# A change to a kernel

A Trainium2 kernel in raw Bass. Each change is traced through the code before it is run; then its result is given, and at the end why.

## The inputs

From the reference program:

~~~python
kernel_name = 'mk_adj_resnorm_d2_adj_r2_2f5a1f'
_drawn_inputs = setup_inputs
def setup_inputs(seed: int=0):
    np.random.seed(seed)
    _w = jnp.asarray
    def _rec_inputs():
        import jax
        import jax.numpy as jnp
        _gk = jax.random.key(seed)
        x = -9.806e-05 + 1 * jax.random.normal(jax.random.fold_in(_gk, 1), (4096, 64), jnp.float32)
        _a = jax.random.bernoulli(jax.random.fold_in(_gk, 2), 0.000488281, (4096, 4096))
        _a = jnp.logical_or(_a, jnp.swapaxes(_a, -1, -2))
        _a = jnp.logical_or(_a, jnp.eye(4096, dtype=bool))
        adj = _a.astype(jnp.int32)
        return (x, adj)
    x, adj = _rec_inputs()
    def _L0_gnn_setup():
        import jax, jax.numpy as jnp
        import numpy as np
        N = 4096
        D = 64
        NEG_INF = -9000000000000000.0
        LEAKY_SLOPE = 0.01
        key = jax.random.key(seed)
        k1, k2, k3 = jax.random.split(key, 3)
        h = jax.random.normal(k1, (N, D), dtype=jnp.float32)
        adj = jax.random.randint(k2, (N, N), 0, 2, dtype=jnp.int32)
        bound = float(np.sqrt(6.0 / (2 * D + 1)))
        a = jax.random.uniform(k3, (2 * D, 1), dtype=jnp.float32, minval=-bound, maxval=bound)
        return {'h': h, 'adj': adj, 'a': a}
    _L0_gnn_all = _L0_gnn_setup()
    _L0_gnn_in = {k: v for k, v in _L0_gnn_all.items() if k in ('a',)}
    del _L0_gnn_all
    def _L1_gnn_setup():
        import jax, jax.numpy as jnp
        import numpy as np
        ALPHA = 0.2
        NEG_INF = -9000000000000000.0
        key = jax.random.key(seed)
        k1, k2, k3, k4 = jax.random.split(key, 4)
        N, F_IN, F_OUT = (512, 64, 64)
        h = jax.random.normal(k1, (N, F_IN), dtype=jnp.float32)
        adj = jax.random.randint(k2, (N, N), 0, 2, dtype=jnp.int32)
        lim_W = 1.414 * np.sqrt(6.0 / (F_IN + F_OUT))
        W = jax.random.uniform(k3, (F_IN, F_OUT), minval=-lim_W, maxval=lim_W, dtype=jnp.float32)
        lim_a = 1.414 * np.sqrt(6.0 / (2 * F_OUT + 1))
        a = jax.random.uniform(k4, (2 * F_OUT, 1), minval=-lim_a, maxval=lim_a, dtype=jnp.float32)
        return {'h': h, 'adj': adj, 'W': W, 'a': a}
    _L1_gnn_all = _L1_gnn_setup()
    _L1_gnn_in = {k: v for k, v in _L1_gnn_all.items() if k in ('W', 'a')}
    del _L1_gnn_all
    return {'x': x, 'adj': adj, 'L0_gnn_a': _L0_gnn_in['a'], 'L1_gnn_W': _L1_gnn_in['W'], 'L1_gnn_a': _L1_gnn_in['a']}
def setup_inputs(seed=0):
    import zlib
    import numpy as np
    out = dict(_drawn_inputs(seed))
    spreads = {}
    factors = {}
    for name, (base, spread) in spreads.items():
        noise = np.random.default_rng([zlib.crc32(name.encode()), seed]).standard_normal(out[name].shape)
        drawn = base * np.exp(spread * noise) if base else spread * noise
        out[name] = jnp.asarray(drawn.astype(out[name].dtype))
    for name, factor in factors.items():
        out[name] = (out[name] * factor).astype(out[name].dtype)
    return out
~~~

## The kernel

This version passes the check below. Parts that the changes do not touch are left out, as marked.

~~~python
from contextlib import ExitStack
import concourse.bass as bass
from concourse import mybir
P = 128
N = 4096
F = 64
NQ = 8
TI = 4
KB = 8
NB = 4
ROWS = TI * P
HALF = N // 2
VCOLS = 1792
FD = F + 1
SPLIT = 3
WC = SPLIT * FD
SR = 4
MR = 2
SLOPE = (0.01, 0.2)
EPS = 1e-5
NO_EDGE = 0x30
EPI = (13, 17)
EARLY = 6 * NB
WEIGH_V, WEIGH_A = 6, 4
ALU = mybir.AluOpType
ACT = mybir.ActivationFunctionType
AX = mybir.AxisListType
# ... lines 28 to 30 left out
I32 = mybir.dt.int32
U32 = mybir.dt.uint32
U16 = mybir.dt.uint16
U8 = mybir.dt.uint8
I8 = mybir.dt.int8
def fast_attention(nc, x, adj, a0, w1, a1, x1_dram, out):
    with ExitStack() as ctx:
        def sb(name, shape, dt):
            return ctx.enter_context(nc.sbuf_tensor(name, shape, dt))
        def ps(name, shape, dt):
            return ctx.enter_context(nc.psum_tensor(name, shape, dt))
        def sem(name):
            return ctx.enter_context(nc.semaphore(name))
        mask_t = sb("mask_t", [P, NQ, KB, TI, P], U32)
        stage = sb("stage", [P, 2 * HALF + 2 * HALF // NB], U32)
        neg = sb("neg", [P, SR, ROWS, NB], I8)
        pos = sb("pos", [P, MR, ROWS, NB], I8)
        wmov = sb("wmov", [P, KB * NB, 2 * WC], BF16)
# ... lines 49 to 54 left out
        ident = sb("ident", [P, P], F32)
# ... lines 56 to 73 left out
        mv = sb("mv", [P, TI, 2], F32)
        def spare(q, half):
            flat = mask_t[:, q, :, :, :].rearrange("p k t i -> p (k t i)").bitcast(F32)
            return flat[:, half * NQ * TI * F:(half + 1) * NQ * TI * F].rearrange("p (t d) -> p t d", d=F)
        x_all, s_prod, d_prod = spare(NQ - 1, 0), spare(NQ - 1, 1), spare(NQ - 2, 0)
        acc = [ps(f"acc{t}", [P, 512], F32) for t in range(TI)]
        tb = ps("tb", [P, 4, P], F32)
        pg = ps("pg", [P, 512], F32)
        srcb = ps("srcb", [P, 2, 512], F32)
        x_landed = sem("x_landed")
        val_landed = sem("val_landed")
        w_landed = sem("w_landed")
        adj_landed = [sem(f"adj_landed{i}") for i in range(2)]
# ... lines 87 to 102 left out
        turned = sem("turned")
        masked = sem("masked")
# ... lines 105 to 127 left out
        mm_done = sem("mm_done")
# ... lines 129 to 132 left out
        bn_part = sem("bn_part")
        bn_done = sem("bn_done")
        elu_exp = sem("elu_exp")
        adj_v = adj.rearrange("(q t p) (h j) -> q t h p j", t=TI, p=P, h=2)
        x_v = x.rearrange("(q t p) d -> q p t d", t=TI, p=P)
        x1_v = x1_dram.rearrange("(q t p) d -> q p t d", t=TI, p=P)
        out_v = out.rearrange("(q t p) d -> q p t d", t=TI, p=P)
        adj_in = stage[:, 0:2 * HALF].bitcast(I32).rearrange("p (s j) -> p s j", s=2)
        enc = stage[:, 2 * HALF:].bitcast(F32).rearrange("p (s w) -> p s w", s=2)
        enc8 = stage[:, 2 * HALF:].bitcast(U8).rearrange("p (s w) -> p s w", s=2)
        w_early = stage[:, 0:EARLY * WC].bitcast(BF16).rearrange("p (c w) -> p c w", w=2 * WC)
        neg16 = neg[:, :, :, :].rearrange("p r i b -> p r (i b)").bitcast(U16)
        pos16 = pos[:, :, :, :].rearrange("p r i b -> p r (i b)").bitcast(U16)
        neg8 = neg[:, :, :, :].bitcast(FP8)
        pos8 = pos[:, :, :, :].bitcast(FP8)
        part = scr[:, 0, :].rearrange("p (t s c) -> p t s c", t=TI, s=2)
        num = scr[:, 1, 0:TI * FD].rearrange("p (t c) -> p t c", t=TI)
        tmp = scr[:, 1, TI * FD:2 * TI * FD].rearrange("p (t c) -> p t c", t=TI)
        zero_row, den, rden, var, rstd, mhalf = (small[:, i, :] for i in range(6))
        def weighed(layer, c0, c1):
            return (w_early if layer == 1 and c1 <= EARLY else wmov)[:, c0:c1]
        def wide(col, c):
            return col.unsqueeze(2).broadcast_to([P, TI, c])
        def later(count):
            return not isinstance(count, int) or count > 0
        def apart(eng, count):
            if not isinstance(count, int):
                eng.nop(nofuse=True)
        def is_first(q):
            return isinstance(q, int) and q == 0
        def is_last(q):
            return isinstance(q, int) and q == NQ - 1
        def all_supertiles(eng, body):
            for layer in range(2):
                body(layer, 0)
                with eng.Fori(1, NQ - 1) as q:
                    body(layer, q)
                body(layer, NQ - 1)
        def prepares(layer, q):
            return layer == 0 and not is_last(q)
        def before(layer, q):
            if is_first(q):
                return None if layer == 0 else (0, NQ - 1, NQ - 1)
            return layer, q - 1, NQ * layer + q - 1
        block = ctx.enter_context(nc.Block())
        @block.sync
        def _(sp):
            sp.dma_start(x_all, x.rearrange("(t p) d -> p t d", p=P)).then_inc(x_landed, 16)
            sp.dma_start(att0[:, :, :], a0.rearrange("(s d) o -> o s d", s=2).partition_broadcast(P)
                         .rearrange("p o s d -> p (o s) d")).then_inc(w_landed, 16)
            def load_adj(q, k):
                if later(KB * q + k - 1):
                    sp.wait_ge(enc_vec, KB * q + k - 1)
                    sp.wait_ge(enc_pool, KB * q + k - 1)
                sp.dma_start(adj_in[:, k % 2, :], adj_v[q, k // 2, k % 2]).then_inc(adj_landed[k % 2], 16)
            load_adj(0, 0)
            for k in range(KB):
                sp.dma_start(val[:, NB * k:NB * (k + 1), 0:F], x.rearrange("(k p b) d -> k p b d", p=P, b=NB)[k])\
                    .then_inc(val_landed, 16)
            for half in range(2):
                sp.dma_start(att1[:, half:half + 1], a1[half * F:(half + 1) * F, :]).then_inc(w_landed, 16)
            sp.dma_start(wl1[:, 0:F], w1).then_inc(w_landed, 16)
            for k in range(1, KB):
                load_adj(0, k)
            def store(layer, q):
                sp.wait_ge(pdone[layer], EPI[layer] * (q + 1))
                sp.dma_start((x1_v if layer == 0 else out_v)[q], xout[:, :, :]).then_inc(stored, 16)
            def load_resid(layer, q):
                if layer == 1:
                    sp.wait_ge(stored, 16 * NQ)
                sp.dma_start(resid[:, :, :], (x_v if layer == 0 else x1_v)[q]).then_inc(res_landed, 16)
            def body(layer, q):
                if prepares(layer, q):
                    for k in range(KB):
                        load_adj(q + 1, k)
                if before(layer, q) is not None:
                    store(*before(layer, q)[0:2])
                load_resid(layer, q)
            all_supertiles(sp, body)
            store(1, NQ - 1)
            sp.wait_ge(stored, 16 * 2 * NQ)
        @block.gpsimd
        def _(pool):
            nc.gpsimd.memset(ident[:, :], 0.0).then_inc(ident_zero, 1)
            nc.gpsimd.memset(ones[:, :], 1.0).then_inc(ones_set, 1)
            nc.gpsimd.memset(mhalf, -0.5).then_inc(ones_set, 1)
            pool.wait_ge(ident_zero, 1)
            nc.gpsimd.affine_select(out=ident[:, :], in_=ident[:, :], compare_op=ALU.not_equal, fill=1.0,
                                    base=0, pattern=[[-1, P]], channel_multiplier=1).then_inc(ident_set, 1)
            nc.gpsimd.memset(val[:, :, F:FD], 1.0).then_inc(ones_col, 1)
            pool.wait_ge(ones_set, 2)
            def encode(q, k):
                pool.wait_ge(adj_landed[k % 2], 16 * (4 * q + k // 2 + 1))
                if later(KB * q + k - 1):
                    pool.wait_ge(turned, KB * q + k - 1)
                apart(pool, q)
                nc.gpsimd.tensor_scalar(enc8[:, k % 2, VCOLS:HALF], adj_in[:, k % 2, VCOLS:HALF], 0.0, float(NO_EDGE),
                                        ALU.is_gt, ALU.add).then_inc(enc_pool, 1)
            def epilogue_sums(layer, q, Q):
                done, base = pdone[layer], EPI[layer] * q
                numf, tmpf = num[:, :, 0:F], tmp[:, :, 0:F]
                pool.wait_ge(acc_free, TI * (Q + 1))
                pool.wait_ge(a_set, 2 * (layer + 1))
                nc.gpsimd.tensor_tensor(num, part[:, :, 0, :], wide(acol[:, layer, 0, q, :], FD), ALU.mult)\
                    .then_inc(done, 1)
                nc.gpsimd.tensor_tensor(tmp, part[:, :, 1, :], wide(acol[:, layer, 1, q, :], FD), ALU.mult)\
                    .then_inc(done, 1)
                pool.wait_ge(done, base + 2)
                nc.gpsimd.tensor_tensor(num, num, tmp, ALU.add).then_inc(done, 1)
            def epilogue_empty_rows(layer, q, Q):
                done, base = pdone[layer], EPI[layer] * q
                numf, tmpf = num[:, :, 0:F], tmp[:, :, 0:F]
                pool.wait_ge(done, base + 3)
                apart(pool, q)
                nc.gpsimd.tensor_scalar(zero_row, num[:, :, F], 0.0, None, ALU.is_equal).then_inc(done, 1)
                pool.wait_ge(done, base + 4)
                nc.gpsimd.tensor_tensor(den, num[:, :, F], zero_row, ALU.add).then_inc(done, 1)
                pool.wait_ge(mean_set, layer + 1)
                nc.gpsimd.tensor_tensor(tmpf, wide(zero_row, F), meanv[:, :].unsqueeze(1)
                                        .broadcast_to([P, TI, F]), ALU.mult).then_inc(done, 1)
                pool.wait_ge(done, base + 6)
                nc.gpsimd.tensor_tensor(numf, numf, tmpf, ALU.add).then_inc(done, 1)
            def epilogue_divide(layer, q, Q):
                done, base = pdone[layer], EPI[layer] * q
                numf, tmpf = num[:, :, 0:F], tmp[:, :, 0:F]
# ... lines 258 to 261 left out
                if layer == 1:
                    apart(pool, q)
                    nc.gpsimd.tensor_scalar(tmpf, numf, 0.0, None, ALU.min).then_inc(done, 1)
                    pool.wait_ge(done, base + 9)
                    apart(pool, q)
                    nc.gpsimd.tensor_scalar(numf, numf, 0.0, None, ALU.max).then_inc(done, 1)
                    pool.wait_ge(elu_exp, q + 1)
                    apart(pool, q)
                    nc.gpsimd.tensor_scalar(tmpf, tmpf, -1.0, None, ALU.add).then_inc(done, 1)
                    pool.wait_ge(done, base + 11)
                    nc.gpsimd.tensor_tensor(numf, numf, tmpf, ALU.add).then_inc(done, 1)
                    pool.wait_ge(done, base + 12)
                pool.wait_ge(res_landed, 16 * (Q + 1))
                nc.gpsimd.tensor_tensor(numf, numf, resid[:, :, :], ALU.add).then_inc(done, 1)
            def epilogue_norm(layer, q, Q):
                done, end = pdone[layer], EPI[layer] * (q + 1)
                numf = num[:, :, 0:F]
                pool.wait_ge(bn_done, TI * (Q + 1))
                apart(pool, q)
                nc.gpsimd.tensor_scalar(var, mv[:, :, 1], EPS, None, ALU.add).then_inc(done, 1)
                pool.wait_ge(done, end - 3)
                nc.gpsimd.tensor_tensor(rstd, var, mhalf, ALU.pow).then_inc(done, 1)
                nc.gpsimd.tensor_tensor(numf, numf, wide(mv[:, :, 0], F), ALU.subtract).then_inc(done, 1)
                pool.wait_ge(done, end - 1)
                if later(Q):
# ... lines 287 to 289 left out
                elif later(q):
                    pool.wait_ge(rows_turned, q)
                nc.gpsimd.tensor_tensor(xout[:, :, :], numf, wide(rstd, F), ALU.mult).then_inc(done, 1)
            for k in range(KB):
                encode(0, k)
            def body(layer, q):
                prep, done = prepares(layer, q), before(layer, q)
                stages = {2: epilogue_sums, 3: epilogue_empty_rows, 4: epilogue_divide, 6: epilogue_norm}
                for k in range(KB):
                    if prep:
                        encode(q + 1, k)
                    if done is not None and k in stages:
                        stages[k](*done)
            all_supertiles(pool, body)
# ... lines 304 to 308 left out
        def _(act):
            act.wait_ge(wt_turned, 1)
            nc.scalar.copy(wl1[:, F:2 * F], pg[0:F, 0:F]).then_inc(wt_copied, 1)
            def exps_of_d(layer, c0, c1, n):
                act.wait_ge(dcen_set, n + 1)
                nc.scalar.activation(bcol[:, 0, c0:c1], dcen[:, c0:c1], ACT.Exp).then_inc(b_set, 1)
                nc.scalar.activation(bcol[:, 1, c0:c1], dcen[:, c0:c1], ACT.Exp, scale=SLOPE[layer])\
                    .then_inc(b_set, 1)
            def exps_of_s(layer):
                act.wait_ge(scen_set, 2 * (layer + 1))
                for side, scale in ((0, 1 - SLOPE[layer]), (1, SLOPE[layer] - 1)):
                    nc.scalar.activation(acol[:, layer, side, :, :].rearrange("p q t -> p (q t)"),
                                         scen[:, side, :], ACT.Exp, scale=scale).then_inc(a_set, 1)
            def round_parts(layer, g):
                w = weighed(layer, NB * g, NB * g + NB)
                for lot in range(2):
                    for side in range(2):
                        c = side * WC + lot * FD
                        act.wait_ge(w_vec, WEIGH_V * (NQ * layer + g) + 2 * lot + side + 1)
                        nc.scalar.copy(w[:, :, c:c + FD], prod[:, side, :, :]).then_inc(w_act, 1)
            def copy_turned(g):
                act.wait_ge(rows_turned, g + 1)
                if later(g):
                    act.wait_ge(projected, g)
                nc.scalar.copy(xt[:, :], pg[0:F, :]).then_inc(xt_set, 1)
            def elu(q):
                act.wait_ge(pdone[1], EPI[1] * q + 9)
                nc.scalar.activation(tmp[:, :, 0:F], tmp[:, :, 0:F], ACT.Exp).then_inc(elu_exp, 1)
            def body(layer, q):
                Q = NQ * layer + q
                done = before(layer, q)
                for k in range(KB):
                    if layer == 0 and is_first(q):
                        round_parts(0, k)
                    u = KB * Q + k
                    if k == 0:
                        act.wait_ge(spread, Q + 1)
                    if later(u - SR + 1):
                        act.wait_ge(mm_done, u - SR + 1)
                    apart(act, q)
                    for b in range(NB):
                        c = NB * k + b
                        if layer == 1 and is_first(q) and k == KB - 1 and b == 0:
                            copy_turned(NQ - 1)
                            exps_of_d(1, EARLY + NB, EARLY + 2 * NB, 3)
                            round_parts(1, 7)
                        ins = nc.scalar.activation(neg[:, k % SR, :, b], srcb[:, q % 2, :], ACT.Sign,
                                                   bias=dcol[:, layer, c:c + 1])
                    ins.then_inc(signs, 1)
                    if layer == 0 and done is not None and k == KB - 1:
                        copy_turned(done[1])
                    if layer == 0 and is_last(q):
                        if k == 1:
                            exps_of_d(1, 0, EARLY, 1)
                        if k >= 2:
                            round_parts(1, k - 2)
                    if layer == 1 and is_first(q):
                        if k == 0:
                            exps_of_d(1, EARLY, EARLY + NB, 2)
                        if k == 1:
                            round_parts(1, 6)
                    if done is not None and done[0] == 1 and k == 5:
                        elu(done[1])
                if layer == 1 and is_first(q):
                    exps_of_s(1)
# ... lines 374 to 378 left out
        def _(dve):
            def encode(q, k):
                dve.wait_ge(adj_landed[k % 2], 16 * (4 * q + k // 2 + 1))
                if later(KB * q + k - 1):
                    dve.wait_ge(turned, KB * q + k - 1)
                apart(dve, q)
                nc.vector.tensor_scalar(enc8[:, k % 2, 0:VCOLS], adj_in[:, k % 2, 0:VCOLS], 0.0, float(NO_EDGE),
                                        ALU.is_gt, ALU.add).then_inc(enc_vec, 1)
            def extract(q, k):
                dve.wait_ge(turned, KB * q + k + 1)
                apart(dve, q)
                half = 4 * (k % 2)
                nc.vector.tensor_scalar(mask_t[:, q, half:half + 4, k // 2, :], tb[:, :, :].bitcast(U32),
                                        0x01010101, 6, ALU.bitwise_and, ALU.logical_shift_left).then_inc(masked, 1)
            def over_rows(a):
                return a.unsqueeze(1).broadcast_to([P, NQ * TI, F])
            def find_max(layer, chunks):
                nc.vector.tensor_reduce(stat[:, 0:1], dcol[:, layer, 0:chunks], AX.X, ALU.max).then_inc(stat_set, 1)
            def spread_max(layer):
                dve.wait_ge(stat_turned, layer + 1)
                nc.vector.tensor_reduce(gst[0:1, 0:1], pg[0:1, 0:P], AX.X, ALU.max).then_inc(gst_set, 1)
            def centre(layer, c0, c1):
                dve.wait_ge(cmax_set, layer + 1)
                nc.vector.tensor_scalar(dcen[:, c0:c1], dcol[:, layer, c0:c1], cmax[:, layer, 0:1], None,
                                        ALU.subtract).then_inc(dcen_set, 1)
            def take_max(layer):
                dve.wait_ge(max_spread, layer + 1)
                nc.vector.tensor_copy(cmax[:, layer, 0:1], pg[:, P:P + 1]).then_inc(cmax_set, 1)
            def clip_s(layer):
                flat = scol[:, layer, :, :].rearrange("p q t -> p (q t)")
                nc.vector.tensor_scalar(scen[:, 0, :], flat, cmax[:, layer, 0:1], 0.0, ALU.add, ALU.min)\
                    .then_inc(scen_set, 1)
                nc.vector.tensor_scalar(scen[:, 1, :], flat, cmax[:, layer, 0:1], 0.0, ALU.add, ALU.max)\
                    .then_inc(scen_set, 1)
            def set_scur(Q, layer, q):
                if later(Q):
                    dve.wait_ge(spread, Q)
                nc.vector.tensor_copy(scur[:, :], scol[:, layer, q, :]).then_inc(scur_set, 1)
            def weigh(layer, g):
                n = NQ * layer + g
                cs = slice(NB * g, NB * g + NB)
                w = weighed(layer, NB * g, NB * g + NB)
                for side in range(2):
                    if later(n):
                        dve.wait_ge(w_vec, WEIGH_V * n)
                    nc.vector.tensor_tensor(prod[:, side, :, :], val[:, cs, :], bcol[:, side, cs].unsqueeze(2)
                                            .broadcast_to([P, NB, FD]), ALU.mult).then_inc(w_vec, 1)
                for side in range(2):
                    dve.wait_ge(w_act, WEIGH_A * n + side + 1)
                    nc.vector.tensor_tensor(prod[:, side, :, :], prod[:, side, :, :],
                                            w[:, :, side * WC:side * WC + FD], ALU.subtract).then_inc(w_vec, 1)
                for side in range(2):
                    c = side * WC + FD
                    dve.wait_ge(w_act, WEIGH_A * n + 2 + side + 1)
                    nc.vector.tensor_tensor(w[:, :, c + FD:c + 2 * FD], prod[:, side, :, :], w[:, :, c:c + FD],
                                            ALU.subtract).then_inc(w_vec, 1)
            def negative(layer, q, k):
                u = KB * (NQ * layer + q) + k
                bits = mask_t[:, q, k, :, :].rearrange("p t i -> p (t i)").bitcast(U16)
                dve.wait_ge(signs, u + 1)
                if layer == 0 and k == 0:
                    dve.wait_ge(masked, KB * (q + 1))
                nc.vector.tensor_tensor(neg16[:, k % SR, :], neg16[:, k % SR, :], bits, ALU.bitwise_and)\
                    .then_inc(negs, 1)
            def positive(layer, q, k):
                u = KB * (NQ * layer + q) + k
                bits = mask_t[:, q, k, :, :].rearrange("p t i -> p (t i)").bitcast(U16)
                if later(u - MR + 1):
                    dve.wait_ge(mm_done, u - MR + 1)
                dve.wait_ge(negs, u + 1)
                nc.vector.tensor_tensor(pos16[:, k % MR, :], neg16[:, k % SR, :], bits, ALU.bitwise_xor)\
                    .then_inc(poss, 1)
            def sum_parts(layer, q, Q):
                if layer == 1 and is_first(q):
                    dve.wait_ge(pdone[0], EPI[0] * NQ)
                elif later(q):
                    dve.wait_ge(pdone[layer], EPI[layer] * q)
                for t in range(TI):
                    if t < TI - 1:
                        dve.wait_ge(acc_ready, (TI - 1) * Q + t + 1)
                    else:
                        dve.wait_ge(mm_done, KB * (Q + 1))
                    nc.vector.tensor_reduce(
                        part[:, t, :, :],
                        acc[t][:, 0:2 * WC].rearrange("p (s r c) -> p s c r", s=2, r=SPLIT),
                        AX.X, ALU.add).then_inc(acc_free, 1)
            def take_reciprocal(layer, q):
                dve.wait_ge(pdone[layer], EPI[layer] * q + 5)
                nc.vector.reciprocal(rden, den).then_inc(recips, 1)
            def take_stats(layer, q, Q):
                dve.wait_ge(pdone[layer], EPI[layer] * (q + 1) - 4)
                for t in range(TI):
                    nc.vector.bn_stats(bst[:, t, :], num[:, t, 0:F]).then_inc(bn_part, 1)
                dve.wait_ge(bn_part, TI * (Q + 1))
                apart(dve, q)
                for t in range(TI):
                    nc.vector.bn_aggr(mv[:, t, :], bst[:, t, :]).then_inc(bn_done, 1)
            def group_values(g):
                dve.wait_ge(projected, g + 1)
                v = pg[:, 0:NB * FD].rearrange("p (b c) -> p b c", c=FD)
                vv = val[:, :, :].rearrange("p (g b) c -> p g b c", b=NB)
                dd = dcol[:, 1, :].rearrange("p (g b) -> p g b", b=NB)
                nc.vector.tensor_copy(vv[:, g, :, 0:F], v[:, :, 0:F]).then_inc(grp_set, 1)
                nc.vector.tensor_copy(dd[:, g, :], v[:, :, F]).then_inc(grp_set, 1)
                nc.vector.tensor_copy(scol[:, 1, g, :], pg[:, NB * FD:NB * FD + TI]).then_inc(grp_set, 1)
            def sum_values():
                nc.vector.tensor_reduce(meanv[:, :], val[:, :, 0:F].rearrange("p c f -> p f c"), AX.X, ALU.add)\
                    .then_inc(mean_sum, 1)
            def take_mean(layer):
                dve.wait_ge(mean_ps, layer + 1)
                nc.vector.tensor_scalar(meanv[:, :], pg[:, 0:F], 1.0 / N, None, ALU.mult).then_inc(mean_set, 1)
            dve.wait_ge(w_landed, 16 * 4)
            dve.wait_ge(x_landed, 16)
# ... lines 492 to 502 left out
            set_scur(0, 0, 0)
            dve.wait_ge(d_set, 1)
            find_max(0, KB * NB)
            extract(0, 0)
            nc.vector.tensor_copy(proj[:, 0:F], wl1[:, 0:F]).then_inc(proj_set, 1)
            dve.wait_ge(wa_ready, 1)
            nc.vector.tensor_copy(proj[:, F:F + 1], pg[0:F, F + 1:F + 2]).then_inc(proj_set, 1)
            nc.vector.tensor_copy(proj[:, F + 1:F + 2], pg[0:F, F:F + 1]).then_inc(proj_set, 1)
            encode(0, 2)
            spread_max(0)
            extract(0, 1)
            take_max(0)
            centre(0, 0, KB * NB)
            clip_s(0)
            for k in range(2, KB):
                if k < KB - 1:
                    encode(0, k + 1)
                extract(0, k)
            dve.wait_ge(b_set, 2)
            def body(layer, q):
                Q = NQ * layer + q
                prep, done = prepares(layer, q), before(layer, q)
                for k in range(KB):
                    if layer == 0 and is_first(q):
                        weigh(0, k)
                    if prep and k == 0:
                        encode(q + 1, 0)
                    if layer == 1 and is_first(q) and k == KB - 1:
                        group_values(NQ - 1)
                        dve.wait_ge(grp_set, 3 * NQ)
                        centre(1, EARLY + NB, EARLY + 2 * NB)
                        clip_s(1)
                        dve.wait_ge(b_set, 8)
                        weigh(1, 7)
# ... lines 537 to 539 left out
                        if k == (5 if done[0] == 0 else 7):
                            take_stats(*done)
                    negative(layer, q, k)
                    if prep and k < KB - 1:
                        encode(q + 1, k + 1)
                    positive(layer, q, k)
                    if done is not None and k == 0:
                        sum_parts(*done)
                    if prep:
                        extract(q + 1, k)
                    if done is not None:
                        if layer == 0 and k == 7:
                            group_values(done[1])
# ... lines 553 to 562 left out
                    if layer == 0 and is_last(q):
                        if k == 0:
                            dve.wait_ge(grp_set, 3 * (NQ - 2))
                            find_max(1, EARLY)
                        if k == 1:
                            spread_max(1)
                            take_max(1)
                            centre(1, 0, EARLY)
                            dve.wait_ge(b_set, 4)
                            dve.wait_ge(turned, KB * NQ)
                        if 2 <= k:
                            weigh(1, k - 2)
                    if layer == 1 and is_first(q):
                        if k == 0:
                            dve.wait_ge(grp_set, 3 * (NQ - 1))
                            centre(1, EARLY, EARLY + NB)
                        if k == 1:
                            dve.wait_ge(b_set, 6)
                            weigh(1, 6)
# ... lines 582 to 590 left out
        def _(pe):
            pe.wait_ge(ident_set, 1)
            pe.wait_ge(w_landed, 16 * 4)
            nc.tensor.transpose(pg[0:F, 0:F], wl1[:, 0:F], ident[0:F, 0:F]).then_inc(wt_turned, 1)
            pe.wait_ge(wt_copied, 1)
            nc.tensor.matmul(pg[0:F, F:F + 2], wl1[:, F:2 * F], att1[:, :], start=True, stop=True)\
                .then_inc(wa_ready, 1)
            def turn_masks(q, k):
                n = KB * q + k
                pe.wait_ge(enc_vec, n + 1)
                pe.wait_ge(enc_pool, n + 1)
                if later(n):
                    pe.wait_ge(masked, n)
                for j in range(4):
                    ins = nc.tensor.transpose(tb[:, j, :], enc[:, k % 2, j * P:(j + 1) * P], ident[:, :])
                ins.then_inc(turned, 1)
            def spread_rows(Q, bank):
                pe.wait_ge(scur_set, Q + 1)
                if later(Q - 1):
                    pe.wait_ge(signs, KB * (Q - 1))
                for t in range(TI):
                    ins = nc.tensor.matmul(srcb[:, bank, t * P:(t + 1) * P], scur[:, t:t + 1].broadcast_to([P, P]),
                                           ident[:, :], start=True, stop=True)
                ins.then_inc(spread, 1)
            def turn_stat(layer):
                pe.wait_ge(stat_set, layer + 1)
                nc.tensor.transpose(pg[0:1, 0:P], stat[:, 0:1], ident[:, :]).then_inc(stat_turned, 1)
            def spread_stat(layer):
                pe.wait_ge(gst_set, layer + 1)
                nc.tensor.matmul(pg[:, P:P + 1], ones[0:1, :], gst[0:1, 0:1], start=True, stop=True)\
                    .then_inc(max_spread, 1)
            def turn_group(g):
                pe.wait_ge(pdone[0], EPI[0] * (g + 1))
                pe.wait_ge(mean_set, 1)
                if later(g):
                    pe.wait_ge(grp_set, 3 * g)
                if is_last(g):
                    pe.wait_ge(cmax_set, 2)
                apart(pe, g)
                for t in range(TI):
                    ins = nc.tensor.transpose(pg[0:F, t * P:(t + 1) * P], xout[:, t, :], ident[:, :])
                ins.then_inc(rows_turned, 1)
            def project_group(g):
                pe.wait_ge(xt_set, g + 1)
                pe.wait_ge(proj_set, 3)
                for b in range(NB):
                    nc.tensor.matmul(pg[:, b * FD:(b + 1) * FD], xt[:, b:ROWS:NB], proj[:, 0:FD],
                                     start=True, stop=True)
                for t in range(TI):
                    c = NB * FD + t
                    ins = nc.tensor.matmul(pg[:, c:c + 1], xt[:, t * P:(t + 1) * P], proj[:, FD:FD + 1],
                                           start=True, stop=True)
                ins.then_inc(projected, 1)
            def products(layer, q, k):
                Q = NQ * layer + q
# ... lines 646 to 651 left out
                for t in range(TI):
                    if k == 0 and later(Q):
                        pe.wait_ge(acc_free, TI * (Q - 1) + t + 1)
                        apart(pe, q)
                    for b in range(NB):
                        c = NB * k + b
                        w = weighed(layer, c, c + 1)
                        for side, m in enumerate((pos8[:, k % MR], neg8[:, k % SR])):
                            first = k == 0 and b == 0 and side == 0
                            last = k == KB - 1 and b == NB - 1 and side == 1
                            ins = nc.tensor.matmul(
                                acc[t][:, side * WC:(side + 1) * WC], m[:, t * P:(t + 1) * P, b],
                                w[:, 0, side * WC:(side + 1) * WC], start=first, stop=last, skip_group_check=True)
                    if k == KB - 1 and t < TI - 1:
                        ins.then_inc(acc_ready, 1)
                ins.then_inc(mm_done, 1)
            def spread_mean(layer):
                pe.wait_ge(mean_sum, layer + 1)
                if layer == 0:
                    pe.wait_ge(cmax_set, 1)
                else:
                    pe.wait_ge(grp_set, 3 * NQ)
                nc.tensor.matmul(pg[:, 0:F], ones[:, :], meanv[:, :], start=True, stop=True).then_inc(mean_ps, 1)
            pe.wait_ge(ones_set, 2)
            turn_masks(0, 0)
            spread_rows(0, 0)
            pe.wait_ge(proj_set, 3)
            turn_stat(0)
            turn_masks(0, 1)
            spread_stat(0)
            for k in range(2, KB):
                turn_masks(0, k)
            def body(layer, q):
                Q = NQ * layer + q
                prep, done = prepares(layer, q), before(layer, q)
                for k in range(KB):
                    if prep:
                        turn_masks(q + 1, k)
                    if layer == 0 and done is not None:
                        if k == 6:
                            turn_group(done[1])
                        if k == 7:
                            project_group(done[1])
                    if layer == 0 and is_first(q) and k == 6:
                        spread_mean(0)
                    if layer == 0 and is_last(q) and k == 1:
                        pe.wait_ge(grp_set, 3 * (NQ - 2))
                        turn_stat(1)
                        spread_stat(1)
                    if layer == 1 and is_first(q):
                        if k == 5:
                            turn_group(NQ - 1)
                        if k == 6:
                            project_group(NQ - 1)
                    if k == 3:
                        if not is_last(q):
                            spread_rows(Q + 1, (q + 1) % 2)
                        elif layer == 0:
                            spread_rows(NQ, 0)
                    products(layer, q, k)
                if layer == 1 and is_first(q):
                    spread_mean(1)
            all_supertiles(pe, body)
def program(nc, x, adj, a0, w1, a1, x1_dram, out):
    fast_attention(nc, x, adj, a0, w1, a1, x1_dram, out)
def kernel(x, adj, L0_gnn_a, L1_gnn_W, L1_gnn_a):
# ... lines 718 to 723 left out
    for name, a in (("x", x), ("adj", adj), ("a0", L0_gnn_a), ("w1", L1_gnn_W), ("a1", L1_gnn_a)):
        a = _np.ascontiguousarray(a)
        arrays[f"in_{name}"] = a
        args.append(nc.dram_tensor(f"in_{name}", a.shape, _mybir.dt.from_np(a.dtype), kind="ExternalInput").ap())
    args.append(nc.dram_tensor("x1_rows", (N, F), F32, kind="Internal").ap())
    args.append(nc.dram_tensor("out_0", (N, F), F32, kind="ExternalOutput").ap())
# ... lines 730 to 733 left out
~~~

## The check

Each version is built for the chip and then run in the instruction-level simulator with its race detector on. The run must end, and the outputs must be finite and agree with the reference within bounds. A version can fail by a data race, a semaphore race, a deadlock, NaN or inf, wrong values, a read of memory that it has not written, or a refusal by the build. The simulator fills memory that was never written with NaN and refuses most reads of bytes that still belong to an earlier tile.

## Change 1, to the kernel above

~~~diff
--- before.py
+++ after.py
@@ -10,7 +10,7 @@
 NB = 4
 ROWS = TI * P
 HALF = N // 2
-VCOLS = 1792
+VCOLS = 1664
 FD = F + 1
 SPLIT = 3
 WC = SPLIT * FD
@@ -20,7 +20,7 @@
 EPS = 1e-5
 NO_EDGE = 0x30
 EPI = (13, 17)
-EARLY = 6 * NB
+EARLY = 6
 WEIGH_V, WEIGH_A = 6, 4
 ALU = mybir.AluOpType
 ACT = mybir.ActivationFunctionType
@@ -42,7 +42,8 @@
         def sem(name):
             return ctx.enter_context(nc.semaphore(name))
         mask_t = sb("mask_t", [P, NQ, KB, TI, P], U32)
-        stage = sb("stage", [P, 2 * HALF + 2 * HALF // NB], U32)
+        adj_in = sb("adj_in", [P, 2, HALF], I32)
+        enc = sb("enc", [P, 2, HALF // NB], F32)
         neg = sb("neg", [P, SR, ROWS, NB], I8)
         pos = sb("pos", [P, MR, ROWS, NB], I8)
         wmov = sb("wmov", [P, KB * NB, 2 * WC], BF16)
@@ -137,10 +138,7 @@
         x_v = x.rearrange("(q t p) d -> q p t d", t=TI, p=P)
         x1_v = x1_dram.rearrange("(q t p) d -> q p t d", t=TI, p=P)
         out_v = out.rearrange("(q t p) d -> q p t d", t=TI, p=P)
-        adj_in = stage[:, 0:2 * HALF].bitcast(I32).rearrange("p (s j) -> p s j", s=2)
-        enc = stage[:, 2 * HALF:].bitcast(F32).rearrange("p (s w) -> p s w", s=2)
-        enc8 = stage[:, 2 * HALF:].bitcast(U8).rearrange("p (s w) -> p s w", s=2)
-        w_early = stage[:, 0:EARLY * WC].bitcast(BF16).rearrange("p (c w) -> p c w", w=2 * WC)
+        enc8 = enc[:, :, :].bitcast(U8)
         neg16 = neg[:, :, :, :].rearrange("p r i b -> p r (i b)").bitcast(U16)
         pos16 = pos[:, :, :, :].rearrange("p r i b -> p r (i b)").bitcast(U16)
         neg8 = neg[:, :, :, :].bitcast(FP8)
@@ -149,8 +147,6 @@
         num = scr[:, 1, 0:TI * FD].rearrange("p (t c) -> p t c", t=TI)
         tmp = scr[:, 1, TI * FD:2 * TI * FD].rearrange("p (t c) -> p t c", t=TI)
         zero_row, den, rden, var, rstd, mhalf = (small[:, i, :] for i in range(6))
-        def weighed(layer, c0, c1):
-            return (w_early if layer == 1 and c1 <= EARLY else wmov)[:, c0:c1]
         def wide(col, c):
             return col.unsqueeze(2).broadcast_to([P, TI, c])
         def later(count):
@@ -168,8 +164,10 @@
                 with eng.Fori(1, NQ - 1) as q:
                     body(layer, q)
                 body(layer, NQ - 1)
-        def prepares(layer, q):
-            return layer == 0 and not is_last(q)
+        def ahead(layer, q, k, steps):
+            if layer == 1 or is_last(q) and k + steps >= KB:
+                return None
+            return q + (k + steps) // KB, (k + steps) % KB
         def before(layer, q):
             if is_first(q):
                 return None if layer == 0 else (0, NQ - 1, NQ - 1)
@@ -192,8 +190,7 @@
             for half in range(2):
                 sp.dma_start(att1[:, half:half + 1], a1[half * F:(half + 1) * F, :]).then_inc(w_landed, 16)
             sp.dma_start(wl1[:, 0:F], w1).then_inc(w_landed, 16)
-            for k in range(1, KB):
-                load_adj(0, k)
+            load_adj(0, 1)
             def store(layer, q):
                 sp.wait_ge(pdone[layer], EPI[layer] * (q + 1))
                 sp.dma_start((x1_v if layer == 0 else out_v)[q], xout[:, :, :]).then_inc(stored, 16)
@@ -202,12 +199,13 @@
                     sp.wait_ge(stored, 16 * NQ)
                 sp.dma_start(resid[:, :, :], (x_v if layer == 0 else x1_v)[q]).then_inc(res_landed, 16)
             def body(layer, q):
-                if prepares(layer, q):
-                    for k in range(KB):
-                        load_adj(q + 1, k)
-                if before(layer, q) is not None:
-                    store(*before(layer, q)[0:2])
-                load_resid(layer, q)
+                for k in range(KB):
+                    if ahead(layer, q, k, 2):
+                        load_adj(*ahead(layer, q, k, 2))
+                    if k == 5:
+                        if before(layer, q) is not None:
+                            store(*before(layer, q)[0:2])
+                        load_resid(layer, q)
             all_supertiles(sp, body)
             store(1, NQ - 1)
             sp.wait_ge(stored, 16 * 2 * NQ)
@@ -290,14 +288,14 @@
                 elif later(q):
                     pool.wait_ge(rows_turned, q)
                 nc.gpsimd.tensor_tensor(xout[:, :, :], numf, wide(rstd, F), ALU.mult).then_inc(done, 1)
-            for k in range(KB):
-                encode(0, k)
+            encode(0, 0)
+            encode(0, 1)
             def body(layer, q):
-                prep, done = prepares(layer, q), before(layer, q)
-                stages = {2: epilogue_sums, 3: epilogue_empty_rows, 4: epilogue_divide, 6: epilogue_norm}
+                done = before(layer, q)
+                stages = {0: epilogue_sums, 1: epilogue_empty_rows, 2: epilogue_divide, 4: epilogue_norm}
                 for k in range(KB):
-                    if prep:
-                        encode(q + 1, k)
+                    if ahead(layer, q, k, 2):
+                        encode(*ahead(layer, q, k, 2))
                     if done is not None and k in stages:
                         stages[k](*done)
             all_supertiles(pool, body)
@@ -320,7 +318,7 @@
                     nc.scalar.activation(acol[:, layer, side, :, :].rearrange("p q t -> p (q t)"),
                                          scen[:, side, :], ACT.Exp, scale=scale).then_inc(a_set, 1)
             def round_parts(layer, g):
-                w = weighed(layer, NB * g, NB * g + NB)
+                w = wmov[:, NB * g:NB * g + NB]
                 for lot in range(2):
                     for side in range(2):
                         c = side * WC + lot * FD
@@ -350,7 +348,7 @@
                         c = NB * k + b
                         if layer == 1 and is_first(q) and k == KB - 1 and b == 0:
                             copy_turned(NQ - 1)
-                            exps_of_d(1, EARLY + NB, EARLY + 2 * NB, 3)
+                            exps_of_d(1, NB * (EARLY + 1), NB * KB, 3)
                             round_parts(1, 7)
                         ins = nc.scalar.activation(neg[:, k % SR, :, b], srcb[:, q % 2, :], ACT.Sign,
                                                    bias=dcol[:, layer, c:c + 1])
@@ -359,14 +357,14 @@
                         copy_turned(done[1])
                     if layer == 0 and is_last(q):
                         if k == 1:
-                            exps_of_d(1, 0, EARLY, 1)
-                        if k >= 2:
-                            round_parts(1, k - 2)
+                            exps_of_d(1, 0, NB * EARLY, 1)
+                        if k >= 3:
+                            round_parts(1, k - 3)
                     if layer == 1 and is_first(q):
                         if k == 0:
-                            exps_of_d(1, EARLY, EARLY + NB, 2)
-                        if k == 1:
-                            round_parts(1, 6)
+                            exps_of_d(1, NB * EARLY, NB * (EARLY + 1), 2)
+                        if k < 2:
+                            round_parts(1, k + 5)
                     if done is not None and done[0] == 1 and k == 5:
                         elu(done[1])
                 if layer == 1 and is_first(q):
@@ -417,7 +415,9 @@
             def weigh(layer, g):
                 n = NQ * layer + g
                 cs = slice(NB * g, NB * g + NB)
-                w = weighed(layer, NB * g, NB * g + NB)
+                w = wmov[:, NB * g:NB * g + NB]
+                if layer == 1:
+                    dve.wait_ge(mm_done, KB * (NQ - 1) + g + 1)
                 for side in range(2):
                     if later(n):
                         dve.wait_ge(w_vec, WEIGH_V * n)
@@ -436,8 +436,8 @@
                 u = KB * (NQ * layer + q) + k
                 bits = mask_t[:, q, k, :, :].rearrange("p t i -> p (t i)").bitcast(U16)
                 dve.wait_ge(signs, u + 1)
-                if layer == 0 and k == 0:
-                    dve.wait_ge(masked, KB * (q + 1))
+                if layer == 0:
+                    dve.wait_ge(masked, u + 1)
                 nc.vector.tensor_tensor(neg16[:, k % SR, :], neg16[:, k % SR, :], bits, ALU.bitwise_and)\
                     .then_inc(negs, 1)
             def positive(layer, q, k):
@@ -503,34 +503,26 @@
             set_scur(0, 0, 0)
             dve.wait_ge(d_set, 1)
             find_max(0, KB * NB)
-            extract(0, 0)
             nc.vector.tensor_copy(proj[:, 0:F], wl1[:, 0:F]).then_inc(proj_set, 1)
             dve.wait_ge(wa_ready, 1)
             nc.vector.tensor_copy(proj[:, F:F + 1], pg[0:F, F + 1:F + 2]).then_inc(proj_set, 1)
             nc.vector.tensor_copy(proj[:, F + 1:F + 2], pg[0:F, F:F + 1]).then_inc(proj_set, 1)
-            encode(0, 2)
+            extract(0, 0)
             spread_max(0)
-            extract(0, 1)
             take_max(0)
             centre(0, 0, KB * NB)
             clip_s(0)
-            for k in range(2, KB):
-                if k < KB - 1:
-                    encode(0, k + 1)
-                extract(0, k)
             dve.wait_ge(b_set, 2)
             def body(layer, q):
                 Q = NQ * layer + q
-                prep, done = prepares(layer, q), before(layer, q)
+                done = before(layer, q)
                 for k in range(KB):
                     if layer == 0 and is_first(q):
                         weigh(0, k)
-                    if prep and k == 0:
-                        encode(q + 1, 0)
                     if layer == 1 and is_first(q) and k == KB - 1:
                         group_values(NQ - 1)
                         dve.wait_ge(grp_set, 3 * NQ)
-                        centre(1, EARLY + NB, EARLY + 2 * NB)
+                        centre(1, NB * (EARLY + 1), NB * KB)
                         clip_s(1)
                         dve.wait_ge(b_set, 8)
                         weigh(1, 7)
@@ -540,13 +532,13 @@
                         if k == (5 if done[0] == 0 else 7):
                             take_stats(*done)
                     negative(layer, q, k)
-                    if prep and k < KB - 1:
-                        encode(q + 1, k + 1)
+                    if ahead(layer, q, k, 2):
+                        encode(*ahead(layer, q, k, 2))
                     positive(layer, q, k)
                     if done is not None and k == 0:
                         sum_parts(*done)
-                    if prep:
-                        extract(q + 1, k)
+                    if ahead(layer, q, k, 1):
+                        extract(*ahead(layer, q, k, 1))
                     if done is not None:
                         if layer == 0 and k == 7:
                             group_values(done[1])
@@ -563,19 +555,19 @@
                     if layer == 0 and is_last(q):
                         if k == 0:
                             dve.wait_ge(grp_set, 3 * (NQ - 2))
-                            find_max(1, EARLY)
+                            find_max(1, NB * EARLY)
                         if k == 1:
                             spread_max(1)
                             take_max(1)
-                            centre(1, 0, EARLY)
+                            centre(1, 0, NB * EARLY)
                             dve.wait_ge(b_set, 4)
-                            dve.wait_ge(turned, KB * NQ)
-                        if 2 <= k:
-                            weigh(1, k - 2)
+                        if k >= 3:
+                            weigh(1, k - 3)
                     if layer == 1 and is_first(q):
                         if k == 0:
                             dve.wait_ge(grp_set, 3 * (NQ - 1))
-                            centre(1, EARLY, EARLY + NB)
+                            centre(1, NB * EARLY, NB * (EARLY + 1))
+                            weigh(1, 5)
                         if k == 1:
                             dve.wait_ge(b_set, 6)
                             weigh(1, 6)
@@ -655,13 +647,12 @@
                         apart(pe, q)
                     for b in range(NB):
                         c = NB * k + b
-                        w = weighed(layer, c, c + 1)
                         for side, m in enumerate((pos8[:, k % MR], neg8[:, k % SR])):
                             first = k == 0 and b == 0 and side == 0
                             last = k == KB - 1 and b == NB - 1 and side == 1
                             ins = nc.tensor.matmul(
                                 acc[t][:, side * WC:(side + 1) * WC], m[:, t * P:(t + 1) * P, b],
-                                w[:, 0, side * WC:(side + 1) * WC], start=first, stop=last, skip_group_check=True)
+                                wmov[:, c, side * WC:(side + 1) * WC], start=first, stop=last, skip_group_check=True)
                     if k == KB - 1 and t < TI - 1:
                         ins.then_inc(acc_ready, 1)
                 ins.then_inc(mm_done, 1)
@@ -677,16 +668,13 @@
             spread_rows(0, 0)
             pe.wait_ge(proj_set, 3)
             turn_stat(0)
-            turn_masks(0, 1)
             spread_stat(0)
-            for k in range(2, KB):
-                turn_masks(0, k)
             def body(layer, q):
                 Q = NQ * layer + q
-                prep, done = prepares(layer, q), before(layer, q)
+                done = before(layer, q)
                 for k in range(KB):
-                    if prep:
-                        turn_masks(q + 1, k)
+                    if ahead(layer, q, k, 1):
+                        turn_masks(*ahead(layer, q, k, 1))
                     if layer == 0 and done is not None:
                         if k == 6:
                             turn_group(done[1])
~~~

### Trace

**Step 1, the hunks in order.**
- `VCOLS` goes from 1792 to 1664: the DVE/Pool split of one encode chunk.
- `EARLY` goes from 24 columns to 6 groups.
- `stage` becomes `adj_in` [P,2,2048] I32 and `enc` [P,2,512] F32; `enc8` is a bitcast of `enc`. `w_early` and `weighed` go, and layer-1 weights go into `wmov`.
- `prepares` becomes `ahead(layer,q,k,steps)`.
- SP: only chunks 0 and 1 are preloaded. Loads run two steps ahead, with store and `load_resid` at k=5.
- Pool: encodes run two ahead, epilogue stages at 0, 1, 2, 4.
- ACT: column bounds use `NB * EARLY`, and `round_parts(1, …)` moves a step later.
- DVE: `weigh` gains an `mm_done` wait. `negative` waits `masked` per chunk. Encode is two ahead, extract one ahead. `wait_ge(turned, KB * NQ)` is removed, `weigh(1, 5)` moves.
- PE: `turn_masks` runs one ahead and products read `wmov`.

**Step 2, space and views.** The old stage held 5120 words (20480 B). The new tensors hold 16384 + 4096 B, so there is no growth. `enc[:, :, :].bitcast(U8)` gives [P,2,2048]; DVE writes 0:1664 and Pool 1664:2048, covering HALF. `enc[:, k % 2, j*P:(j+1)*P]` covers 512 words for j=0..3. Every byte transposed is written under `enc8` first.

**Step 3, `ahead`.** `layer == 1 or is_last(q) and k + steps >= KB` groups as intended. Body(0,0): steps=2 gives (0,2)..(0,7),(1,0),(1,1). A loop trip at q=6 ends with (7,0),(7,1). Body(0,7) gives (7,2)..(7,7), then None. Steps=1 gives (0,1)..(7,7) once each. Prologues supply loads 0,1, Pool encodes 0,1, one turn and one extract. DVE's encodes of chunks 0 and 1 lie in the lines left out; the old printed code began at `encode(0, 2)`, so they sit there.

**Step 4, the slot rings.** With n = 8q+k:
- Load n waits enc_vec and enc_pool ≥ n-1, so chunk n-2 has been read from the same `adj_in` slot. That encode waited for its own landing on that parity semaphore, so one DMA is outstanding per semaphore; this meets the Trainium skill's DMA rule of one semaphore per in-flight slot.
- Encode n waits turned ≥ n-1: the transpose of n-2 has finished reading `enc`.
- `turn_masks` n waits enc counts n+1 and masked ≥ n, so `tb` was drained by extract n-1.
- Extract n waits turned ≥ n+1.
- `negative` u waits masked ≥ u+1. Extract u was issued at step u-1, and the prologue extracted 0. At (0,7,7) masked reaches 64, so layer 1's reads are ordered too.

**Step 5, can the tighter pipeline lock up? Early steps.** At step 0 of supertile q, Pool encodes chunk 2, then sums waits `acc_free`. DVE step 0 reaches `sum_parts` after encode 2, needing PE's products of the previous k=7 and, through `pdone`, Pool's epilogue of an earlier supertile. Extract of chunk 1 then needs PE step 0's turn, whose Pool encode ran at step 7 before. No cycle.

At step 2 Pool encodes chunk 4 and then divides, which needs DVE's reciprocal; its step is left out. Were the reciprocal at DVE step 4, DVE would need extract 4 at step 3, whose Pool encode precedes the divide. A call at step 5 would need chunk 5, encoded after the divide. The printed lines do not fix that step; empty rows formerly at Pool step 3 and divide at 4 suggest a call by 4. This remains an open risk.

**Step 6, later steps.** Pool step 4 encodes chunk 6, then norm waits `bn_done`. DVE's `take_stats` is at the start of step 5, needing extract 5; Pool encoded chunk 5 at step 3. DVE step 5 then encodes 7, and SP loads 7 at its step 5 before the store. SP's store waits for norm, which now has its statistics. The SP step 6 load follows, and DVE step 6 needs it; nothing in norm's printed waits needs DVE step 6. `rows_turned` ≥ q comes from PE k=6 of the preceding body. PE k=6 `turn_group` waits for norm. ACT's copy at k=7, projection and `group_values` follow without feeding back.

In layer 1 Pool has no encodes, so waiting for elu at ACT k=5 and stats at DVE k=7 holds no encode up.

**Step 7, residual and stores.** Is `resid` overwritten early? `load_resid` follows a store that waits the full `pdone`, past the residual add. The next consumer is the following body's divide, with `res_landed` ≥ 16*(Q+1). For layer 1, `stored` ≥ 16*NQ is reachable: store(0,7) is issued just before it at body(1,0), k=5.

**Step 8, weights overwritten in place.** Does `weigh(1,g)` clobber columns PE still reads? `dve.wait_ge(mm_done, KB * (NQ - 1) + g + 1)`: g=0 needs 57, the products of (0,7,0), the last layer-0 reader of columns 0..3. g=4 at k=7 needs 61. ACT's rounding copies wait for `w_vec` raised after that, so they inherit the order. For deadlock: at step 3 PE needs poss of step 0 only, already raised. For groups 0 to 6, `signs` of step k precedes `round_parts` on ACT, and DVE's `negative(k)` is already past it.

The removed `turned` wait guarded the `stage` alias, which no longer exists.

**Step 9, weight indices.** `centre(1,0,24)` makes dcen_set 2, exps n=1 wait 2, b_set becomes 4, and groups 0..5 are allowed. At body(1,0) k=0, `centre(1,24,28)` gives dcen_set 3 before `weigh(1,5)`, so ACT's exps (wait 3) then `round_parts(1,5)` match in order. k=1 is `weigh(1,6)` after b_set 6. k=7 covers 28..32 and group 7. Both engines use groups 0..7 once each, so `w_vec` counts 6n and `w_act` 4n hold. Group 5 values come from body(0,6), k=7; grp_set ≥ 18 at (0,7) k=0 orders them. PE's wait for weights is left out; the counters it could use are unchanged.

**Step 10, prologue.** PE does `turn_stat` after proj_set 3, so the `pg` reads are over. `spread_stat` follows gst_set. DVE's `extract(0,0)` needs PE's early `turn_masks(0,0)`. PE's first `turn_masks(0,1)` needs masked 1. `encode(0,2)` waits turned 1. The later `pg` write in `spread_mean(0)` waits cmax_set 1. The scratch in mask slabs 6 and 7 is overwritten only from extract(6,0) on, far after `d_set` and the prologue reads.

**Step 11, weighing.** The riskiest new access is the in-place rewrite of `wmov` under layer 0's last products; the `mm_done` wait in `weigh` closes it. The rings close by their own counts. The residual doubt is the unseen reciprocal step, which would produce a deadlock. The forecast is a pass.

Verdict before the run: it passes the check (chance of passing: 86 in 100).

### Result

The version read memory that it had not written, or went out of bounds.

~~~text
RuntimeError: Attempt to read data for sbuf tensor mask_t (id: 6) accessed memory that's partially uninitialized
~~~

## Trying a fix

The message names `mask_t`. `adj_v[q, k // 2, k % 2]` loads one row tile and half of the columns, so `extract(q, k)` fills four key blocks at only `t = k // 2`. But `negative(layer, q, k)` reads key block k at all four `t`: step 0 needs chunks 0, 2, 4 and 6. Change 1 extracts one step ahead and lowers the `masked` wait from `KB * (q + 1)` to `u + 1`. At `negative(0, 0, 0)` only chunk 0 is extracted, leaving `t` = 1 to 3 unwritten. A repair that keeps extracting one step ahead must make chunk k carry what step k reads. Waiting for eight chunks would deadlock, since later extracts follow on the same engine. So load, transpose and extract must treat a chunk as one 512-column key block over four row tiles; encoding is elementwise and its counts stay.

~~~diff
--- before.py
+++ after.py
@@ -135,5 +135,5 @@
         bn_done = sem("bn_done")
         elu_exp = sem("elu_exp")
-        adj_v = adj.rearrange("(q t p) (h j) -> q t h p j", t=TI, p=P, h=2)
+        adj_v = adj.rearrange("(q t p) (k j) -> q k p t j", t=TI, p=P, k=KB)
         x_v = x.rearrange("(q t p) d -> q p t d", t=TI, p=P)
         x1_v = x1_dram.rearrange("(q t p) d -> q p t d", t=TI, p=P)
@@ -183,5 +183,6 @@
                     sp.wait_ge(enc_vec, KB * q + k - 1)
                     sp.wait_ge(enc_pool, KB * q + k - 1)
-                sp.dma_start(adj_in[:, k % 2, :], adj_v[q, k // 2, k % 2]).then_inc(adj_landed[k % 2], 16)
+                sp.dma_start(adj_in[:, k % 2, :].rearrange("p (t j) -> p t j", t=TI), adj_v[q, k])\
+                    .then_inc(adj_landed[k % 2], 16)
             load_adj(0, 0)
             for k in range(KB):
@@ -386,6 +387,5 @@
                 dve.wait_ge(turned, KB * q + k + 1)
                 apart(dve, q)
-                half = 4 * (k % 2)
-                nc.vector.tensor_scalar(mask_t[:, q, half:half + 4, k // 2, :], tb[:, :, :].bitcast(U32),
+                nc.vector.tensor_scalar(mask_t[:, q, k, :, :], tb[:, :, :].bitcast(U32),
                                         0x01010101, 6, ALU.bitwise_and, ALU.logical_shift_left).then_inc(masked, 1)
             def over_rows(a):
~~~

Each 512-column run encodes to 128 words, so transpose j holds row tile j and extract n fills exactly the block that `negative` reads after `masked` reaches n+1. Column `512*k + 4*p + b` still matches `val`. Byte totals and semaphore counts do not change. The remaining risks are the three-dimensional DMA view with a register q, the left-out weight and reciprocal waits, and a later fault that this early stop hid. These weigh less than the closed gap. Chance of passing: 85 in 100.

The patched version passed the check.

The passing run confirms the regrouped layout in the simulator; the patched version was not run on a chip. The patch cures the fault: `extract` n now fills the block that `negative` n reads. It adds no wait and keeps the change's lookahead. It gives up the long source runs of a load: 512 adjacent columns per row in place of 2048. The three edits belong together, and none was tested alone.

## Why change 1 failed

The deciding rule is that a count does not order a read behind bytes that its producer writes only in later steps. It comes from the indices of `extract` and `negative`. Before the change, extraction ran a whole supertile ahead, and the wait for all eight extracts came before the first read, so the layout was safe. A chip, not run, would AND signs with stale bits: the read precedes the remaining writes in DVE's own code.

The trace in hindsight. Step 4 went wrong: "`negative` u waits masked ≥ u+1. Extract u was issued at step u-1, and the prologue extracted 0." It compared counts and took extract u to fill what `negative` u reads, without opening the destination index `half:half + 4, k // 2`. The load's `adj_v[q, k // 2, k % 2]` was a second clue, and the replaced wait a third: it asked for eight extracts before the first read.

Step 2 checked the bytes of `enc` but not those of `mask_t`, and step 11 named `wmov` as the riskiest access. Step 5 left a deadlock over the reciprocal open. The patched version leaves that schedule as it was and ran to its end, so the doubt did not come true. The same run found no fault in the in-place rewrite of `wmov`.

To carry over. When a change replaces a wait for a whole group of producer steps with a wait per step, compare the slice each producer writes with the slice each consumer reads; matching step numbers and semaphore counts do not show that one step fills the other's operand.
